# Deeper landing buffer for the gathered neighbour rows: ring size, credits and id-load waits

A Trainium2 kernel in raw Bass, reviewed for correctness before it was run.

## The reference

~~~python
import numpy as np
import jax
import jax.numpy as jnp
def _softmax(x, axis=-1):
    return jax.nn.softmax(x, axis=axis)
def _gelu(x):
    return jax.nn.gelu(x, approximate=True)
def _silu(x):
    return jax.nn.silu(x)
def _sigmoid(x):
    return jax.nn.sigmoid(x)
def _layernorm(x, axis=-1, eps=1e-5):
    m = jnp.mean(x, axis=axis, keepdims=True)
    v = jnp.var(x, axis=axis, keepdims=True)
    return (x - m) / jnp.sqrt(v + eps)
def _scatter_add(tgt, idx, src, axis=0):
    return tgt.at[idx].add(src)
def _segment_sum(src, seg, n):
    return jax.ops.segment_sum(src, seg, n)
kernel_name = 'mk_adj_resnorm_d2_adj_128_ea5a1b'
def setup_inputs(seed: int = 0):
    np.random.seed(seed)
    _w = jnp.asarray
    def _rec_inputs():
        import jax
        import jax.numpy as jnp
        _gk = jax.random.key(seed)
        x = -0.000929 + 1 * jax.random.normal(jax.random.fold_in(_gk, 1), (8192, 128), jnp.float32)
        _w = (1.0 + jnp.arange(8192, dtype=jnp.float32)) ** -0.5
        _w = _w / _w.mean()
        _pij = jnp.clip(0.000488281 * _w[:, None] * _w[None, :], 0.0, 1.0)
        _a = jax.random.uniform(jax.random.fold_in(_gk, 2), (8192, 8192)) < _pij
        _a = jnp.logical_or(_a, jnp.eye(8192, dtype=bool))
        _af = _a.astype(jnp.float32)
        adj = _af
        return x, adj
    x, adj = _rec_inputs()
    def _L0_gnn_setup():
        import jax, jax.numpy as jnp
        import numpy as np
        N = 8192
        F_IN = 128
        F_OUT = 128
        BLOCK = 64
        def _graph_pool(out, adj):
            neg = jnp.asarray(jnp.finfo(out.dtype).min, out.dtype)
            def body(_, adj_blk):
                masked = jnp.where(adj_blk[:, :, None] != 0, out[None, :, :], neg)
                return (None, jnp.max(masked, axis=1))
            _, blocks = jax.lax.scan(body, None, adj.reshape(N // BLOCK, BLOCK, N))
            return blocks.reshape(N, out.shape[-1])
        key = jax.random.key(seed)
        k_in, k_adj, k_w, k_b = jax.random.split(key, 4)
        x = jax.random.normal(k_in, (N, F_IN), dtype=jnp.float32)
        adj = (jax.random.uniform(k_adj, (N, N)) < 0.01).astype(jnp.float32)
        adj = adj.at[jnp.arange(N), jnp.arange(N)].set(1.0)
        stdv = 1.0 / np.sqrt(F_OUT)
        weight = jax.random.uniform(k_w, (F_IN, F_OUT), minval=-stdv, maxval=stdv, dtype=jnp.float32)
        bias = jax.random.uniform(k_b, (F_OUT,), minval=-stdv, maxval=stdv, dtype=jnp.float32)
        return {'input': x, 'adj': adj, 'weight': weight, 'bias': bias}
    _L0_gnn_all = _L0_gnn_setup()
    _L0_gnn_in = {k: v for k, v in _L0_gnn_all.items() if k in ('weight', 'bias', )}
    del _L0_gnn_all
    def _L1_gnn_setup():
        import jax, jax.numpy as jnp
        import numpy as np
        N = 8192
        D = 128
        EPS = 1e-07
        NEG = -1000000000.0
        key = jax.random.key(seed)
        kx, ka, kb = jax.random.split(key, 3)
        x = jax.random.normal(kx, (N, D), dtype=jnp.float32)
        adj = jax.random.randint(ka, (N, N), 0, 2).astype(jnp.float32)
        adj = adj.at[jnp.arange(N), jnp.arange(N)].set(1.0)
        beta = jax.random.uniform(kb, (1,), dtype=jnp.float32)
        return {'x': x, 'adj': adj, 'beta': beta}
    _L1_gnn_all = _L1_gnn_setup()
    _L1_gnn_in = {k: v for k, v in _L1_gnn_all.items() if k in ('beta', )}
    del _L1_gnn_all
    return {
        "x": x,
        "adj": adj,
        "L0_gnn_weight": _L0_gnn_in["weight"],
        "L0_gnn_bias": _L0_gnn_in["bias"],
        "L1_gnn_beta": _L1_gnn_in["beta"],
    }
def reference(x, adj, L0_gnn_weight, L0_gnn_bias, L1_gnn_beta):
    import jax
    import jax.numpy as jnp
    def _L0_gnn_ref(input, adj, weight, bias):
        import jax, jax.numpy as jnp
        import numpy as np
        N = 8192
        F_IN = 128
        F_OUT = 128
        BLOCK = 64
        def _graph_pool(out, adj):
            neg = jnp.asarray(jnp.finfo(out.dtype).min, out.dtype)
            def body(_, adj_blk):
                masked = jnp.where(adj_blk[:, :, None] != 0, out[None, :, :], neg)
                return (None, jnp.max(masked, axis=1))
            _, blocks = jax.lax.scan(body, None, adj.reshape(N // BLOCK, BLOCK, N))
            return blocks.reshape(N, out.shape[-1])
        h = input @ weight
        out = jnp.maximum(adj @ h + bias, 0.0)
        return _graph_pool(out, adj)
    def _L1_gnn_ref(x, adj, beta):
        import jax, jax.numpy as jnp
        import numpy as np
        N = 8192
        D = 128
        EPS = 1e-07
        NEG = -1000000000.0
        norm2 = jnp.linalg.norm(x, axis=1, keepdims=True)
        cos = beta * (x @ x.T) / (norm2 @ norm2.T + EPS)
        masked = cos + (1.0 - adj) * NEG
        P = jax.nn.softmax(masked, axis=1)
        return P @ x
    x = _layernorm(x + _L0_gnn_ref(x, adj, L0_gnn_weight, L0_gnn_bias), axis=-1)
    x = _layernorm(x + _L1_gnn_ref(x, adj, L1_gnn_beta), axis=-1)
    return x
_drawn_inputs = setup_inputs
def setup_inputs(seed=0):
    import zlib
    import numpy as np
    out = dict(_drawn_inputs(seed))
    spreads = {}
    factors = {}
    for name, (base, spread) in spreads.items():
        noise = np.random.default_rng([zlib.crc32(name.encode()), seed]).standard_normal(out[name].shape)
        drawn = base * np.exp(spread * noise) if base else spread * noise
        out[name] = jnp.asarray(drawn.astype(out[name].dtype))
    for name, factor in factors.items():
        out[name] = (out[name] * factor).astype(out[name].dtype)
    return out
~~~

## The kernel before

This version passed the check below.

Parts that the change does not touch are left out, as marked.

~~~python
import numpy as np
import concourse.bass as bass
from concourse import mybir
from contextlib import ExitStack
def adj_resnorm_program(nc, x, adj, weight, bias, beta, out):
    fp32, bf16 = mybir.dt.float32, mybir.dt.bfloat16
    u32, i32 = mybir.dt.uint32, mybir.dt.int32
    ALU = mybir.AluOpType
    ACT = mybir.ActivationFunctionType
    AX = mybir.AxisListType
    P = 128
    N, F = adj.shape[0], weight.shape[1]
    TILES = N // P
    SLICE = 512
    SLICES = N // SLICE
    PER = SLICE // P
    SUBS = 4
    SUBW = N // SUBS
    SPS = SUBW // SLICE
    LANES = (8, 8, 4, 2)
    PART_ROW = (0, 16, 32, 64)
    PARTS = len(LANES)
    ENTRIES = PARTS + TILES - 1
    PAIRS = TILES // 2
    COLS = 16
    GR = 16
    QD = 4
    RINGS = 16
    CREDIT = RINGS // 2
    QUAD, IDS = 16 * QD, 32
    TW = F + 4
    FLAT = ENTRIES * N + 4 * GR
    HC = 4
    CHUNKS = TILES // HC
    LNB = 8
    LN_EPS, COS_EPS = 1e-5, 1e-7
    HP = P // 2
    lists = [nc.dram_tensor(f"lists{i}", [HP, FLAT], u32, kind="Internal").ap() for i in range(2)]
    codes0 = nc.dram_tensor("codes0", [P, SLICE], fp32, kind="Internal").ap()
    tab_h = nc.dram_tensor("tab_h", [N + 1, F], fp32, kind="Internal").ap()
    tab0 = nc.dram_tensor("tab0", [N + 1, F], fp32, kind="Internal").ap()
    tab1 = nc.dram_tensor("tab1", [N + 1, TW], fp32, kind="Internal").ap()
    ctx = ExitStack()
    with ctx:
        def sb(name, shape, dt):
            return ctx.enter_context(nc.sbuf_tensor(name, shape, dt))
        def pb(name, shape, dt):
            return ctx.enter_context(nc.psum_tensor(name, shape, dt))
        def sem(name):
            return ctx.enter_context(nc.semaphore(name))
        big = sb("big", [P, 2 * SUBS * SUBW], fp32)
        row1 = big[:, 0:TILES * TW].rearrange("p (t w) -> p t w", w=TW)
        rows_sb = sb("rows_sb", [P, TILES, F], fp32)
        list_sb = sb("list_sb", [P, N + 3 * GR], u32)
        ofs = sb("ofs", [1, ENTRIES + 1], u32)
        got = sb("got", [P, 2 * RINGS + 1, TW], fp32)
        idx = [[sb(f"idx{i}_{h}", [P, GR], u32) for h in range(2)] for i in range(2)]
        stage = got[:].rearrange("p k w -> p (k w)")[:, 0:4 * HC * P].rearrange("p (b t f) -> p b t f", b=4, t=HC)
        squares = list_sb[:, 0:2 * LNB * F].bitcast(fp32).rearrange("p (k f) -> p k f", f=F)
        xs = [stage[:, i] for i in range(2)]
        xT = [stage[:, 2 + i] for i in range(2)]
        pow_id = sb("pow_id", [P, SLICES, P], bf16)
        neg_id = sb("neg_id", [P, P], bf16)
        ident = sb("ident", [P, P], fp32)
        to_row = sb("to_row", [P, PARTS, P], fp32)
        to_lane = sb("to_lane", [P, PARTS, P], fp32)
        bit = sb("bit", [P, SLICES], i32)
        base = sb("base", [P, SLICES], fp32)
        lane = sb("lane", [P, PARTS + 1], i32)
        first_col = sb("first_col", [P, PARTS + 1], fp32)
        code0 = sb("first_code", [P, SLICE], fp32)
        part_code = [sb(f"part_code{i}", [P, SLICE // LANES[i]], fp32) for i in range(PARTS)]
        is_set = sb("is_set", [P, SLICE], bf16)
        top = sb("top", [P, COLS], fp32)
        topi = sb("topi", [P, COLS], i32)
        col = sb("col", [P, COLS], u32)
        colf = sb("colf", [P, COLS], fp32)
        bits = sb("bits", [P, COLS, SLICES], i32)
        cand = sb("cand", [P, COLS, SLICES], fp32)
        best = sb("best", [P, 8], fp32)
        cnt = sb("cnt", [P, 32], fp32)
        cnt_t = sb("cnt_t", [P, 32], fp32)
        cnt_m = sb("cnt_m", [P, 32], fp32)
        cnt_u = sb("cnt_u", [P, 32], fp32)
        cnt_q = sb("cnt_q", [1, 4, 2], fp32)
        most = sb("most", [1, 2], fp32)
        mosti = sb("mosti", [1, 2], u32)
        length = sb("length", [1, 1], fp32)
        lengthi = sb("lengthi", [1, 1], i32)
        w_sb = sb("w_sb", [P, F], fp32)
        bias_sb = sb("bias_sb", [1, F], fp32)
        ones = sb("ones", [1, P], fp32)
        beta_sb = sb("beta_sb", [P, 1], fp32)
        shift = sb("shift", [P, 1], fp32)
        zeros = sb("zeros", [P, TW], fp32)
        zids = sb("zids", [P, 2 * GR], u32)
        most2 = sb("most2", [P, 2, F], fp32)
        pooled = sb("pooled", [P, F], fp32)
        pooledT = sb("pooledT", [P, P], fp32)
        ownc = [sb(f"ownc{i}", [P, TW], fp32) for i in range(2)]
        ownl = sb("ownl", [P, PARTS, TW], fp32)
        prod = sb("prod", [P, 2, F], fp32)
        dots = sb("dots", [P, 2], fp32)
        den = sb("den", [P, 2], fp32)
        score = sb("score", [P, 2], fp32)
        expo = sb("expo", [P, 2], fp32)
        diag = sb("diag", [P, 2, P], fp32)
        own_score = sb("own_score", [P, TILES], fp32)
        own_den = sb("own_den", [P, TILES], fp32)
        own_expo = sb("own_expo", [P, TILES], fp32)
        own_diag = sb("own_diag", [P, 2, P], fp32)
        stats = sb("stats", [P, 2 * LNB, 6], fp32)
        mv = sb("mv", [P, 2 * LNB, 2], fp32)
        nw = sb("nw", [P, 6, 2 * LNB], fp32)
        code = [pb(f"code_ps{i}", [P, SLICE], fp32) for i in range(2)]
        ps_t = pb("ps_t", [P, HC, P], fp32)
        ps_h = pb("ps_h", [P, HC, F], fp32)
        agg = [pb(f"agg{i}", [P, F], fp32) for i in range(2)]
        wsum = [pb(f"wsum{i}", [P, TW], fp32) for i in range(2)]
        consts = sem("consts")
        params = sem("params")
        loaded = sem("loaded")
        x_in = [sem(f"x_in{i}") for i in range(2)]
        x_turned = sem("x_turned")
        xT_copied = sem("xT_copied")
        h_done = sem("h_done")
        h_copied = sem("h_copied")
        h_saved = sem("h_saved")
        adj_in = [sem(f"adj_in{i}") for i in range(2 * SUBS)]
        adj_used = sem("adj_used")
        code_ready = [sem(f"code_ready{i}") for i in range(2)]
        code_used = [sem(f"code_used{i}") for i in range(2)]
        code0_ready = sem("code0_ready")
        code0_saved = sem("code0_saved")
        part_in = sem("part_in")
        list_ready = sem("list_ready")
        list_saving = sem("list_saving")
        list_saved = sem("list_saved")
        ends_saved = sem("ends_saved")
        SUMS, MAXIMA, ATTEND = range(3)
        idx_in = [[[sem(f"idx_in{w}_{i}_{h}") for h in range(2)] for i in range(2)] for w in range(3)]
        quad_in = [[[sem(f"quad_in{w}_{r}_{i}") for i in range(2)] for r in range(2)] for w in range(3)]
        landed = [sem(f"landed{w}") for w in range(3)]
        used = [sem(f"used{w}") for w in range(3)]
        agg_done = [sem(f"agg_done{i}") for i in range(2)]
        relu_done = [sem(f"relu_done{i}") for i in range(2)]
        tab0_saved = sem("tab0_saved")
        x_again = sem("x_again")
        part_done = sem("part_done")
        part_turned = sem("part_turned")
        pooledT_ready = sem("pooledT_ready")
        pooledT_turned = sem("pooledT_turned")
        block1_done = sem("block1_done")
        tab1_saved = sem("tab1_saved")
        ownl_done = sem("ownl_done")
        own_scored = sem("own_scored")
        own_copied = sem("own_copied")
        own_ready = sem("own_ready")
        score_ready = sem("score_ready")
        score_used = sem("score_used")
        diag_ready = sem("diag_ready")
        diag_used = sem("diag_used")
        sum_done = sem("sum_done")
        sum_used = sem("sum_used")
        block2_done = sem("block2_done")
        out_saved = sem("out_saved")
        zeros_saved = sem("zeros_saved")
        block = ctx.enter_context(nc.Block())
        CONSTS = 8 + 2 + 3 * SLICES + 4 * PARTS + PARTS + 1
        class Count:
            def __init__(self, e, name):
                self.e, self.r = e, e.alloc_register(name)
                e.reg_mov(self.r, 0)
            def value(self, most=1 << 22):
                return self.e.snap(self.r, min_val=0, max_val=most)
            def set(self, v):
                self.e.reg_mov(self.r, v)
            def add(self, n=1):
                self.e.reg_add(self.r, self.r, n)
        def within(v, least, most, why="slots lie within the lists at their longest"):
            return nc.s_assert_within(v, least, most, skip_runtime_bounds_check_because=why)
        def end_of(e, entry):
            return e.value_load(ofs[0:1, entry + 1:entry + 2] if isinstance(entry, int)
                                else ofs[0:1, bass.ds(entry + 1, 1)], min_val=2, max_val=FLAT - 4 * GR)
        def at(buf, t):
            return buf[:, t, :] if isinstance(t, int) else buf[:, bass.ds(t, 1), :].rearrange("p a f -> p (a f)")
        def rows(table, t, ahead, tiles=1):
            if isinstance(t, int):
                return table[t * P + ahead:(t + tiles) * P + ahead, :]
            return table[bass.ds(t * P + ahead, tiles * P), :]
        ids_at = {}
        def load_ids(e, which, pa, start, n, first=True, others=True, told=None):
            ahead, from_ = ids_at[e]
            def half(q, h, first):
                ahead.set(start + q + h * GR)
                if not first:
                    e.wait_ge(used[which], (start + q) // 2 + h * (GR // 2))
                from_.set(ahead.value())
                begin = from_.value(FLAT - 2 * GR)
                for part in range(2):
                    e.dma_start(idx[pa][h][part * HP:(part + 1) * HP, :],
                                lists[part][:, bass.ds(begin, GR)]).then_inc(idx_in[which][pa][h], 16)
                if told:
                    told[pa][h].add()
            if first:
                half(0, 0, True)
                with e.If(n > GR):
                    half(0, 1, True)
                e.nop()
            if others:
                with e.If(n > 2 * GR):
                    with e.Fori(2 * GR, n, 2 * GR) as q:
                        half(q, 0, False)
                        with e.If(n > q + GR):
                            half(q, 1, False)
                        e.nop()
                    e.nop()
                e.nop()
        @block.sync
        def _(sp):
            sp.dma_start(w_sb[:], weight).then_inc(loaded, 16)
            sp.dma_start(bias_sb[:], bias.rearrange("(a f) -> a f", a=1)).then_inc(loaded, 16)
            sp.dma_start(beta_sb[:], beta.rearrange("(a f) -> a f", a=1).to_broadcast([P, 1])).then_inc(loaded, 16)
            def load_tile(t, bank, j):
                for s in range(SUBS):
                    i = bank * SUBS + s
                    if not isinstance(j, int):
                        sp.wait_ge(adj_used, (j - 1) * 2 * SUBS + i + 1)
                    sp.dma_start(big[:, i * SUBW:(i + 1) * SUBW],
                                 rows(adj, t, 0)[:, s * SUBW:(s + 1) * SUBW]).then_inc(adj_in[i], 16)
            load_tile(0, 0, 0)
            load_tile(TILES - 1, 1, 0)
            back = Count(sp, "sp_back")
            back.set(TILES - 1)
            with sp.Fori(1, PAIRS) as j:
                load_tile(j, 0, j)
                back.add(-1)
                load_tile(back.value(TILES - 1), 1, j)
            ids_at[sp] = (Count(sp, "sp_ahead"), Count(sp, "sp_from"))
            sp.wait_ge(adj_used, TILES * SUBS)
            n = TILES // 4
            for c in range(4):
                sp.dma_start(row1[:, c * n:(c + 1) * n, 0:F], x[c * n * P:(c + 1) * n * P, :]
                             .rearrange("(t p) f -> p t f", p=P)).then_inc(x_again, 16)
            sp.wait_ge(list_ready, ENTRIES)
            total = end_of(sp, ENTRIES - 1)
            sp.wait_ge(ends_saved, 32)
            for i in range(2):
                sp.wait_ge(agg_done[i], PAIRS)
            load_ids(sp, MAXIMA, 0, 0, total)
            sp.wait_ge(block1_done, PAIRS // LNB)
            load_ids(sp, ATTEND, 0, 0, total)
            sp.wait_ge(out_saved, 2 * 16 * PAIRS // LNB)
        @block.gpsimd
        def _(pool):
            for m in (ident, pow_id, neg_id, zeros, zids):
                pool.memset(m[:], 0.0 if m is not zids else 0).then_inc(consts, 1)
            for m in (ones, to_row, to_lane):
                pool.memset(m[:], 1.0).then_inc(consts, 1)
            pool.wait_ge(consts, 8)
            for m, fill in ((ident, 1.0), (neg_id, -1.0)):
                pool.affine_select(out=m[:], in_=m[:], compare_op=ALU.not_equal, fill=fill, base=0,
                                   pattern=[[-1, P]], channel_multiplier=1).then_inc(consts, 1)
            for s in range(SLICES):
                pool.affine_select(out=pow_id[:, s, :], in_=pow_id[:, s, :], compare_op=ALU.not_equal,
                                   fill=float(1 << s), base=0, pattern=[[-1, P]],
                                   channel_multiplier=1).then_inc(consts, 1)
                pool.memset(bit[:, s:s + 1], 1 << s).then_inc(consts, 1)
                pool.memset(base[:, s:s + 1], float(s * SLICE + 1)).then_inc(consts, 1)
            for p in range(PARTS + 1):
                pool.iota(lane[:, p:p + 1], pattern=[[0, 1]], base=0, channel_multiplier=1).then_inc(consts, 1)
            for sign in (1, -1):
                for p, (n, r) in enumerate(zip(LANES, PART_ROW)):
                    b = n * r if sign > 0 else n - 1 - n * r
                    pool.affine_select(out=to_row[:, p, :], in_=to_row[:, p, :], compare_op=ALU.is_ge, fill=0.0,
                                       base=b, pattern=[[-sign * n, P]], channel_multiplier=sign).then_inc(consts, 1)
                    pool.affine_select(out=to_lane[:, p, :], in_=to_lane[:, p, :], compare_op=ALU.is_ge, fill=0.0,
                                       base=b, pattern=[[sign, P]], channel_multiplier=-sign * n).then_inc(consts, 1)
                if sign > 0:
                    pool.wait_ge(consts, CONSTS - 2 * PARTS)
            issued = [[Count(pool, f"issued{r}_{i}") for i in range(2)] for r in range(2)]
            taken = [[Count(pool, f"taken{i}_{h}") for h in range(2)] for i in range(2)]
            def start_counts(which):
                for r in range(2):
                    for i in range(2):
                        pool.nop().then_inc(idx_in[which][r][i], IDS)
                        issued[r][i].set(0)
                        taken[r][i].set(1)
            def have_landed(which, r, i):
                pool.wait_ge(quad_in[which][r][i], issued[r][i].value() * QUAD)
            def landed_so_far(which, pa, i, starts, very_first):
                if starts and not very_first:
                    for k in range(2):
                        have_landed(which, 1 - pa, k)
                elif not starts:
                    have_landed(which, pa, (i + 1) % 2)
                pool.nop().then_inc(landed[which], 1)
            def gather(which, pa, table, width, start, n, q, first, whole, very_first=False):
                def quad(i):
                    h, k0 = i // 4, i % 4 * QD
                    if i % 4 == 0:
                        taken[pa][h].add()
                        pool.wait_ge(idx_in[which][pa][h], taken[pa][h].value() * IDS)
                    if not first or i >= 4:
                        pool.wait_ge(used[which], (start + q) // 2 + 2 * i + 2)
                    issued[pa][i % 2].add()
                    for k in range(k0, k0 + QD):
                        pool.indirect_dma_start(
                            out=got[:, pa * RINGS + k, 0:width], out_offset=None, in_=table,
                            in_offset=bass.IndirectOffsetOnAxis(ap=idx[pa][h][:, k:k + 1], axis=0),
                        ).then_inc(quad_in[which][pa][i % 2], 16)
                    landed_so_far(which, pa, i, first and i == 0, very_first)
                    if i + 1 < 8:
                        if whole:
                            quad(i + 1)
                        else:
                            with pool.If(n > q + QD * (i + 1)):
                                quad(i + 1)
                            pool.nop()
                quad(0)
            def all_landed(which, rings):
                for r in range(rings):
                    for i in range(2):
                        have_landed(which, r, i)
                pool.nop().then_inc(landed[which], 1)
            start_counts(SUMS)
            start, before = Count(pool, "pool_start"), Count(pool, "pool_before")
            pool.wait_ge(h_saved, 16 * CHUNKS)
            pool.wait_ge(zeros_saved, 16 * 3)
            def sums(last_entry, entries, pa, very_first=False):
                pool.wait_ge(list_ready, entries)
                end = end_of(pool, last_entry)
                s = start.value(FLAT - 4 * GR)
                n = within(end - s, 4, FLAT)
                pool.wait_ge(used[SUMS], before.value() // 2 + CREDIT)
                gather(SUMS, pa, tab_h, F, s, n, 0, True, False, very_first)
                with pool.If(n > 32):
                    with pool.Fori(32, n, 32) as q:
                        gather(SUMS, pa, tab_h, F, s, n, q, False, False)
                    pool.nop()
                pool.nop()
                before.set(s)
                start.set(end)
            sums(PARTS, PARTS + 1, 0, True)
            sums(PARTS + 2, PARTS + 3, 1)
            with pool.Fori(1, PAIRS // 2) as v:
                for pa in range(2):
                    last = v * 4 + 2 * pa + PARTS
                    sums(last, last + 1, pa)
            all_landed(SUMS, 2)
            total = end_of(pool, ENTRIES - 1)
            for which, saved, value, table, width in ((MAXIMA, tab0_saved, 16 * TILES, tab0, F),
                                                      (ATTEND, tab1_saved, 32 * PAIRS // LNB, tab1, TW)):
                start_counts(which)
                pool.wait_ge(saved, value)
                gather(which, 0, table, width, 0, total, 0, True, True, True)
                with pool.Fori(32, total - 31, 32) as q:
                    gather(which, 0, table, width, 0, total, q, False, True)
                rest = within(total // 32 * 32, 32, FLAT)
                with pool.If(total > rest):
                    gather(which, 0, table, width, 0, total, rest, False, False)
                pool.nop()
                all_landed(which, 1)
        @block.tensor
        def _(pe):
            pe.wait_ge(consts, CONSTS)
            pe.wait_ge(loaded, 48)
            for w in (SUMS, ATTEND):
                for _ in range(CREDIT):
                    pe.nop().then_inc(used[w], 1)
            pe.nop().then_inc(diag_used, 1)
            def codes(bank, j, c, s):
                for sub in range(SUBS):
                    i = bank * SUBS + sub
                    pe.wait_ge(adj_in[i], j * 16 + 16)
                    high = big[:, i * SUBW:(i + 1) * SUBW].bitcast(bf16)
                    for k in range(SPS):
                        mm = pe.matmul(code[bank][:], pow_id[:, sub * SPS + k, :],
                                       high[:, 2 * SLICE * k + 1:2 * SLICE * (k + 1):2],
                                       start=(sub == 0 and k == 0), stop=(sub == SUBS - 1 and k == SPS - 1))
                    mm.then_inc(adj_used, 1)
                pe.matmul(code[bank][:, c * P:(c + 1) * P], at(pow_id, s), neg_id[:],
                          start=False, stop=True, skip_group_check=True).then_inc(code_ready[bank], 1)
            codes(0, 0, 0, 0)
            def turn(c, i):
                pe.wait_ge(x_in[i], c // 2 * 16 + 16)
                if not (isinstance(c, int) and c == 0):
                    pe.wait_ge(xT_copied, c)
                for k in range(HC):
                    mm = pe.transpose(ps_t[:, k, :], xs[i][:, k, :], ident[:])
                mm.then_inc(x_turned, 1)
            def times_w(c, i):
                pe.wait_ge(xT_copied, c + 1)
                if not (isinstance(c, int) and c == 0):
                    pe.wait_ge(h_copied, c)
                for k in range(HC):
                    mm = pe.matmul(ps_h[:, k, :], xT[i][:, k, :], w_sb[:], start=True, stop=True)
                mm.then_inc(h_done, 1)
            turn(0, 0)
            turn(1, 1)
            times_w(0, 0)
            with pe.Fori(1, CHUNKS // 2) as v:
                for i in range(2):
                    turn(v * 2 + i, i)
                    times_w(v * 2 + i - 1, 1 - i)
            times_w(CHUNKS - 1, 1)
            end, quads, slots = Count(pe, "pe_end"), Count(pe, "pe_quads"), Count(pe, "pe_slots")
            def add_neighbours(entry, pa, bank, lhsT):
                pe.wait_ge(list_ready, entry + 1)
                until = end_of(pe, entry)
                with pe.Fori(end.value(FLAT - 4 * GR), until, 2):
                    pe.wait_ge(landed[SUMS], slots.value() // QD + quads.value() + 2)
                    k = slots.value() % RINGS + pa * RINGS
                    pe.matmul(agg[bank][:], lhsT, at(got, k)[:, 0:F], start=False, stop=False, skip_group_check=True)
                    pe.matmul(agg[bank][:], lhsT, at(got, k + 1)[:, 0:F], start=False, stop=False,
                              skip_group_check=True).then_inc(used[SUMS], 1)
                    slots.add(2)
                end.set(until)
            def aggregate(t, bank, j, pa, entry):
                if not isinstance(j, int):
                    pe.wait_ge(relu_done[bank], j)
                elif j > 0:
                    pe.wait_ge(relu_done[bank], j)
                else:
                    pe.wait_ge(h_copied, CHUNKS)
                pe.matmul(agg[bank][:], ones[:], bias_sb[:], start=True, stop=False, skip_group_check=True)
                pe.matmul(agg[bank][:], ident[:], at(rows_sb, t), start=False, stop=False, skip_group_check=True)
                if isinstance(j, int) and j == 0 and bank == 0:
                    for p in range(PARTS):
                        add_neighbours(p, pa, bank, to_row[:, p, :])
                else:
                    add_neighbours(entry, pa, bank, ident[:])
                pe.drain().then_inc(agg_done[bank], 1)
                if bank == 1:
                    quads.add((slots.value() + QD - 1) // QD)
                    slots.set(0)
            codes(1, 0, PER - 1, SLICES - 1)
            def step(v, b, sums=True):
                j = v * PER + b
                pa = b % 2
                pe.wait_ge(code_used[0], j)
                codes(0, j, b, v)
                if sums:
                    aggregate(j - 2, 0, j - 2, pa, (j - 2) * 2 + PARTS - 1)
                pe.wait_ge(code_used[1], j)
                codes(1, j, PER - 1 - b, SLICES - 1 - v)
                if sums:
                    aggregate(TILES + 1 - j, 1, j - 2, pa, (j - 2) * 2 + PARTS)
            for b in range(1, PER):
                step(0, b, b > 1)
            with pe.Fori(1, PAIRS // PER) as v:
                for b in range(PER):
                    step(v, b)
            for j in (PAIRS - 2, PAIRS - 1):
                aggregate(j, 0, j, j % 2, j * 2 + PARTS - 1)
                aggregate(TILES - 1 - j, 1, j, j % 2, j * 2 + PARTS)
            for p in range(PARTS):
                pe.wait_ge(part_done, p + 1)
                pe.transpose(ps_t[:, 0, :], pooled[:], ident[:]).then_inc(part_turned, 1)
            pe.wait_ge(pooledT_ready, 1)
            pe.transpose(ps_t[:, 1, :], pooledT[:], ident[:]).then_inc(pooledT_turned, 1)
            pe.wait_ge(block1_done, PAIRS // LNB)
            for p in range(PARTS):
                mm = pe.matmul(ps_h[:, p, :], to_lane[:, p, :], row1[:, 0, 0:F], start=True, stop=True)
                mm = pe.matmul(ps_t[:, p, 0:TW - F], to_lane[:, p, :], row1[:, 0, F:TW], start=True, stop=True)
            mm.then_inc(ownl_done, 1)
            end.set(0)
            place, first, second = Count(pe, "pe_place"), Count(pe, "pe_first"), Count(pe, "pe_second")
            def weighted(bank, weights, values, start=False):
                return pe.matmul(wsum[bank][:, 0:F + 2], weights, values, start=start, stop=False,
                                 skip_group_check=True)
            def attend(bank, j, entry):
                if not (isinstance(j, int) and j == 0):
                    pe.wait_ge(sum_used, j * 2 + bank - 1)
                pe.wait_ge(own_copied, j * 2 + bank + 1)
                pe.wait_ge(own_ready, j * 2 + bank + 1)
                weighted(bank, own_diag[:, bank, :], ownc[bank][:, 0:F + 2], True)
                entries = range(PARTS) if isinstance(j, int) and j == 0 and bank == 0 else [entry]
                for e in entries:
                    until = end_of(pe, e)
                    with pe.Fori(end.value(FLAT - 4 * GR), until, 2) as s:
                        place.set(s % RINGS)
                        first.set(s + 1)
                        second.set(s + 2)
                        pe.wait_ge(diag_ready, first.value())
                        weighted(bank, diag[:, 0, :], at(got, place.value(RINGS - 2))[:, 0:F + 2]).then_inc(diag_used, 1)
                        pe.wait_ge(diag_ready, second.value())
                        weighted(bank, diag[:, 1, :], at(got, place.value(RINGS - 2) + 1)[:, 0:F + 2]
                                 ).then_inc(used[ATTEND], 1)
                    end.set(until)
                pe.drain().then_inc(sum_done, 1)
# ... lines 492 to 497 left out
        def _(act):
# ... lines 499 to 542 left out
            start, end = Count(act, "act_start"), Count(act, "act_end")
            first = [Count(act, f"act_first{i}") for i in range(2)]
            told = [[Count(act, f"act_told{i}_{h}") for h in range(2)] for i in range(2)]
            for c in (*told[0], *told[1]):
# ... lines 547 to 571 left out
            def first_ids(pa):
                act.wait_ge(used[SUMS], first[1 - pa].value() // 2 + CREDIT)
                begin, until = start.value(FLAT - 4 * GR), end.value(FLAT - 4 * GR)
                load_ids(act, SUMS, pa, begin, within(until - begin, 4, FLAT), others=False, told=told)
                first[pa].set(begin)
                start.set(until)
            def other_ids(pa):
                begin, until = first[pa].value(FLAT - 4 * GR), first[1 - pa].value(FLAT - 4 * GR)
                load_ids(act, SUMS, pa, begin, within(until - begin, 4, FLAT), first=False, told=told)
            def relu(t, bank, j):
                act.wait_ge(agg_done[bank], j + 1)
# ... lines 583 to 605 left out
            relus(PAIRS - 2)
            first[0].set(end.value(FLAT - 4 * GR))
            other_ids(1)
            relus(PAIRS - 1)
# ... lines 610 to 626 left out
            def attend(bank, j, entry):
                part0 = isinstance(j, int) and j == 0 and bank == 0
                if not (isinstance(j, int) and j == 0):
                    act.wait_ge(sum_done, j * 2 + bank - 1)
                t = j if bank == 0 else TILES - 1 - j
                weight = own_expo[:, t:t + 1] if isinstance(t, int) else own_expo[:, bass.ds(t, 1)]
                act.activation(own_diag[:, bank, :], ident[:], ACT.Copy, scale=weight).then_inc(own_ready, 1)
                for e in (range(PARTS) if part0 else [entry]):
                    until = end_of(act, e)
                    spread = to_row[:, e, :] if part0 else ident[:]
                    with act.Fori(end.value(FLAT - 4 * GR), until, 2) as s:
                        sets.add()
                        last0.set(s // 2 + 1)
                        last1.set(s // 2 + CREDIT)
                        act.drain()
                        act.wait_ge(score_ready, sets.value())
# ... lines 643 to 645 left out
                        act.activation(diag[:, 0, :], spread, ACT.Copy, scale=expo[:, 0:1]).then_inc(diag_ready, 1)
                        act.wait_ge(used[ATTEND], last1.value())
                        act.activation(diag[:, 1, :], spread, ACT.Copy, scale=expo[:, 1:2]).then_inc(diag_ready, 1)
                    end.set(until)
# ... lines 650 to 666 left out
        def _(dve):
            dve.memset(cnt[:], 0.0)
            dve.memset(cnt_m[:], 0.0)
            dve.memset(ofs[0:1, 0:1], 0)
            for _ in range(CREDIT):
                dve.nop().then_inc(used[MAXIMA], 1)
            dve.wait_ge(loaded, 48)
            dve.tensor_scalar(den[:, 0:1], beta_sb[:], -1.0, None, ALU.mult)
# ... lines 675 to 739 left out
            def extract(entry, part, codes, after=None):
# ... lines 741 to 746 left out
                dve.wait_ge(list_saved, entry + 1)
                dve.tensor_scalar(lengthi[:], most[0:1, 1:2], QD - 1.0, 1.0, ALU.max, ALU.add)
                dve.memset(list_sb[:, COLS:COLS + 2 * GR], 0)
                dve.drain()
# ... lines 751 to 783 left out
                dve.tensor_tensor(next_, this, length[:], ALU.add)
                if after is not None:
                    dve.drain().then_inc(after, 1)
                    dve.nop().then_inc(list_ready, 1)
# ... lines 788 to 810 left out
            T = 2 * LNB
# ... lines 812 to 829 left out
            def maximum(entry):
# ... lines 831 to 833 left out
                with dve.Fori(end.value(FLAT - 4 * GR), until, 2) as s:
                    dve.wait_ge(landed[MAXIMA], s // QD + 2)
                    dve.tensor_tensor(most2[:], most2[:], got[:, bass.ds(s % RINGS, 2), 0:F], ALU.max
                                      ).then_inc(used[MAXIMA], 1)
                    dve.drain()
                end.set(until)
# ... lines 840 to 920 left out
            def scores(entry, own):
                until = end_of(dve, entry)
                with dve.Fori(end.value(FLAT - 4 * GR), until, 2) as s:
                    place.set(s % RINGS)
                    quad.set(s // QD + 2)
                    dve.drain()
                    dve.wait_ge(landed[ATTEND], quad.value())
                    pair = got[:, bass.ds(place.value(RINGS - 2), 2), :]
                    for i in range(2):
                        dve.scalar_tensor_tensor(prod[:, i, :], pair[:, i, 0:F], 1.0, own[:, 0:F], ALU.mult, ALU.mult,
# ... lines 931 to 945 left out
            finish(0, 0, 0)
            def pair_of_tiles(j, first=False):
                own_row(j, 0)
                scores(j * 2 + PARTS - 1, ownc[0])
                if not first:
                    finish(TILES - j, 1, j * 2 - 1)
                own_row(TILES - 1 - j, 1)
# ... lines 953 to 967 left out
_INS = ["x", "adj", "L0_gnn_weight", "L0_gnn_bias", "L1_gnn_beta"]
def kernel(**inputs):
# ... lines 970 to 973 left out
    args = [nc.dram_tensor(f"in_{n}", a.shape, mybir.dt.from_np(a.dtype), kind="ExternalInput").ap()
            for n, a in arrays.items()]
    out = nc.dram_tensor("out", inputs["x"].shape, mybir.dt.float32, kind="ExternalOutput").ap()
# ... lines 977 to 980 left out
~~~

## The change

The change doubles the number of landing slots per ring in `got` from 16 to 32, so the gathers can run further ahead of TensorE and VectorE in the sums, maxima and attention passes. `CREDIT` follows from `RINGS`. The id-load wait is rewritten so that the id halves, which keep their 16 columns, are refilled at the same point in the list as before. The gather's first group may now issue all eight quads before it waits for consumption.

~~~diff
--- before.py
+++ after.py
@@ -24,9 +24,9 @@
     PAIRS = TILES // 2
     COLS = 16
     GR = 16
     QD = 4
-    RINGS = 16
+    RINGS = 32
     CREDIT = RINGS // 2
     QUAD, IDS = 16 * QD, 32
     TW = F + 4
     FLAT = ENTRIES * N + 4 * GR
@@ -193,9 +193,9 @@
             ahead, from_ = ids_at[e]
             def half(q, h, first):
                 ahead.set(start + q + h * GR)
                 if not first:
-                    e.wait_ge(used[which], (start + q) // 2 + h * (GR // 2))
+                    e.wait_ge(used[which], (start + q) // 2 + h * (GR // 2) + CREDIT - GR // 2)
                 from_.set(ahead.value())
                 begin = from_.value(FLAT - 2 * GR)
                 for part in range(2):
                     e.dma_start(idx[pa][h][part * HP:(part + 1) * HP, :],
@@ -300,9 +300,9 @@
                     h, k0 = i // 4, i % 4 * QD
                     if i % 4 == 0:
                         taken[pa][h].add()
                         pool.wait_ge(idx_in[which][pa][h], taken[pa][h].value() * IDS)
-                    if not first or i >= 4:
+                    if not first or i >= RINGS // QD:
                         pool.wait_ge(used[which], (start + q) // 2 + 2 * i + 2)
                     issued[pa][i % 2].add()
                     for k in range(k0, k0 + QD):
                         pool.indirect_dma_start(
~~~

## The check

The check is the build for the chip, then a run in the instruction-level simulator with its race detector on. The run must end, and the outputs must be finite and agree with the reference within bounds. The ways it can end:

A. it passes
B. a data race: two accesses to the same memory (SBUF, PSUM or DRAM) that nothing orders, a PSUM bank conflict among them
C. a semaphore race: a wait that different increments can meet, or an increment or clear that is not ordered with a wait and can change what the wait sees
D. deadlock or hang: instructions wait on each other for ever, whether the build finds the cycle, the simulator stops, or the run times out
E. NaN or inf turns up in an output or on the way
F. wrong values: finite, but they differ from the reference by more than the check allows
G. a read of memory that was never written or still holds another tile's data, or an access out of bounds
H. the build refuses the kernel: no space, an operand or instruction that the hardware rules do not allow, or a check of the builder such as low-precision accumulation
I. the chip stops the program with an error

## The review, before the run

**Space.** `got` becomes 65 × 132 × 4 = 34,320 bytes per partition, up from 17,424. Adding every `sb(...)` gives about 195.5 KB. The Trainium skill's SBUF page leaves about 208 KiB usable on trn2, so it fits. `stage` takes the first 2048 words of `got`, which end inside row 15. PSUM is untouched.

**Credits.** `used` now starts at 16. The reuse wait `(start + q) // 2 + 2 * i + 2` means that slots up to start+q+4i+4−32 are consumed, which is right for a 32-slot ring. `sums`, `first_ids` and `last1` all use `CREDIT` and scale with it.

**Id halves.** `(start + q) // 2 + h * 8 + 16 - 8`, less the 16 initial credits, requires slots below start+q+16h−16 to be consumed. That is the same point as before, and the old ids of that half have been gathered by then. Safe.

**Deadlock.** Half 0 of group q needs slots below q−16 consumed, and the quads of the previous group already cover them. Half 1 needs slots below q, which quad 0 of the group releases. The `landed` counts are per quad and do not change. No cycle found.

**Consumer addresses.** PE uses `slots.value() % RINGS + pa * RINGS`. The maxima use `got[:, bass.ds(s % RINGS, 2), 0:F]`. Attention uses `s % RINGS`. All now walk rows 0..31 of a ring, within the 65 rows.

**Producer addresses: the least trusted place.** `h, k0 = i // 4, i % 4 * QD` is unchanged, and so is `out=got[:, pa * RINGS + k, 0:width]`. `k` runs 0..15 for both halves. That is right for the column of `idx[pa][h]`, but the landing row has no `h * GR` term.
- Quads 4..7 therefore land in rows 0..15 again, on top of quads 0..3.
- Rows 16..31 and 48..63 are never written. `stage` does not reach them either.
- With `RINGS = 16` the same expression was correct, because slot 16 did wrap to row 0.

**Is it reached?** Row 0 has about 180 neighbours over eight lanes. Lane 0 holds columns 0..63 and about an eighth of the rest, near 30 slots. The first `sums` covers all four parts plus tile 63, so n is well above 32 and all eight quads issue.

**What orders the overwrite.** The guard is now `if not first or i >= RINGS // QD`, that is `i >= 8`, which is never true for the first group. Quad 4 writes rows 0..3 with no wait on `used[SUMS]`. PE reads rows 0..3 for slots 0..3 after `landed` reaches only 2, which covers quad 0 alone. Nothing orders that read against quad 4's DMA.

Late PE reads do not close this. Pool stops at `landed` = 8, having waited for quad 6 but not quad 7. The next group needs ids whose load waits for `used` = 24, so slots 0..15 must be consumed first. PE's reads of rows 12..15 for slots 12..15 therefore have no ordering after quad 7's writes, even when every increment so far is credited to the wait. Quads 0 and 4 are ordered against each other by `have_landed`, so the conflict is DMA write against matmul read.

**What comes after.** Slot 16 reads row 16, which still holds the NaN fill. That read waits for `landed` = 6, and PE reaches it after slots 0..15, so the unordered accesses come earlier. Without race detection, the run would fail on unwritten memory or NaN, and the first 16 slots would hold the wrong neighbours.

**Semaphores.** Each semaphore keeps its writers, and the counts per quad are unchanged.

Chances: A 2%, B 66%, C 2%, D 3%, E 12%, F 4%, G 9%, H 1%, I 1%.

Forecast: B.

## The result

The version read memory that it had not written, or went out of bounds.

~~~text
RuntimeError: Attempt to read data for sbuf tensor got (id: 10) accessed memory that's uninitialized
~~~

## The repair

A later version passed the same check. Against the failing version:

~~~diff
--- before.py
+++ after.py
@@ -300,19 +300,19 @@
                     h, k0 = i // 4, i % 4 * QD
                     if i % 4 == 0:
                         taken[pa][h].add()
                         pool.wait_ge(idx_in[which][pa][h], taken[pa][h].value() * IDS)
                     if not first or i >= RINGS // QD:
                         pool.wait_ge(used[which], (start + q) // 2 + 2 * i + 2)
                     issued[pa][i % 2].add()
                     for k in range(k0, k0 + QD):
                         pool.indirect_dma_start(
-                            out=got[:, pa * RINGS + k, 0:width], out_offset=None, in_=table,
+                            out=got[:, pa * RINGS + (i * QD + k - k0) % RINGS, 0:width], out_offset=None, in_=table,
                             in_offset=bass.IndirectOffsetOnAxis(ap=idx[pa][h][:, k:k + 1], axis=0),
                         ).then_inc(quad_in[which][pa][i % 2], 16)
                     landed_so_far(which, pa, i, first and i == 0, very_first)
                     if i + 1 < 8:
                         if whole:
                             quad(i + 1)
                         else:
                             with pool.If(n > q + QD * (i + 1)):
                                 quad(i + 1)
~~~

## Why

**The fault.** The producer and the consumers of `got` disagree about the ring's length. The change sets `RINGS = 32`, and every consumer follows it. TensorE computes `k = slots.value() % RINGS + pa * RINGS`, and the other two passes use `s % RINGS`.

The gather does not follow. It keeps `h, k0 = i // 4, i % 4 * QD` and writes `out=got[:, pa * RINGS + k, 0:width]`. There `k` is the column inside one half of the ids, which has `GR = 16` columns, so it never exceeds 15:

- quads 0 to 3 (`h = 0`) write rows 0 to 15;
- quads 4 to 7 (`h = 1`) write rows 0 to 15 again;
- with `pa = 1` both halves write rows 32 to 47.

Rows 16 to 31 and 48 to 63 get no gather. The staging view does not fill them either: `stage` takes 4 * 4 * 128 = 2048 words of 132-word rows, so it ends inside row 15. With `RINGS = 16` the same expression was right, because slot 16 wrapped to row 0.

**From there to the message.** In the first `aggregate`, `slots` starts at 0, `quads` is 0 and `pa` is 0. `add_neighbours` takes two slots per trip, so its ninth trip, counted over the entries of that aggregation, has `slots` = 16. The wait asks for 16 // 4 + 0 + 2 = 6 increments of `landed[SUMS]`. Pool makes the sixth at quad 5, after quad 4 has landed, but in rows 0 to 3. TensorE then reads `at(got, k)[:, 0:F]` with `k` = 16, a row that no instruction shown has written. That matches "sbuf tensor got (id: 10) accessed memory that's uninitialized". Row 0 of `adj` has about 180 expected neighbours over eight lanes, so slot 16 is reached early.

**The repair.** One line changes: `out=got[:, pa * RINGS + (i * QD + k - k0) % RINGS, 0:width]`. Since `k - k0` runs 0 to 3, the eight quads now write rows 0 to 31 of the ring, the rows the consumers read. The id column stays `idx[pa][h][:, k:k + 1]`, which is correct because the id halves kept their 16 columns. The `% RINGS` changes nothing at 32 rows; it would restore the old wrap at 16.

This is a cure. The unwritten rows now receive the neighbours meant for them. It also ends the overwrite of slots 0 to 15 by slots 16 to 31, which `if not first or i >= RINGS // QD` had left without a wait in the first group. That guard, the new `CREDIT - GR // 2` term in the id wait and the larger credits are all kept in the passing version, so they are not the fault.

**Not settled.** The message names the tensor, not the row, the instruction or the pass. That the read is the matmul at slot 16 is inferred from the code as printed, parts of which are left out. Nothing shown says why the race detector did not first report quads 4 to 7 against TensorE's reads of rows 0 to 15. It may judge later, or it may hold those accesses ordered.

## On a chip

Yes, by the code: neighbours 16 to 31 of a group would land on neighbours 0 to 15, and slots 16 to 31 would be summed from whatever bytes those rows held, so the result would be wrong. On a chip the first group's gathers could also overwrite rows that TensorE is still reading, since no wait orders the two. No chip run is shown.

## The review in hindsight

The review found the cause exactly: "the landing row has no `h * GR` term", with "Rows 16..31 and 48..63 are never written". It then chose B, while the result is G, to which it gave 9%.

The step that went wrong is what was drawn from "That read waits for `landed` = 6, and PE reaches it after slots 0..15, so the unordered accesses come earlier." It assumed that an unordered pair which comes earlier in the program is also reported before a refused read. Nothing in the code fixes when the race detector reports, and that was not checked.

The two consequences were also not equally certain. The overwrite counts as a race only if the detector holds a gather's write and a matmul's read unordered, and the review needed a long argument about which increments a wait is credited with. The read of row 16 needs no such argument. No instruction shown writes that row, and TensorE reads it in any schedule in which the first aggregation passes sixteen slots. The review had both facts, and had even closed off `stage` as a possible writer. Weighing them was a reason to give G more than 9%.

## What to carry to other kernels

When a ring is deepened, evaluate the producer's slot index and the consumer's slot index over one full turn, and check that they name the same row for each slot. An index that happens to wrap at the old depth, here one borrowed from a 16-column id buffer, stays in range and shows nothing until the depth changes. A read of rows that nothing writes does not depend on how the engines interleave, and here the simulator refused it, so weigh it at least as heavily as a race from the same cause.
